# A change to a kernel

A Trainium2 kernel in raw Bass. Each change is traced through the code before it is run; then its result is given, and at the end why.

## The inputs

From the reference program:

~~~python
kernel_name = 'mk_flamingo_gated_d1_seqx_r4_828ff6'
~~~

The reference program's inputs, by name, type and shape:

~~~text
x: float32 [8, 256, 1024]
ctx_4096: float32 [8, 256, 1024]
g_xattn: float32 [1]
g_ffn: float32 [1]
L0_ffn_W: float32 [1024, 1024]
L0_ffn_b: float32 [1024]
L0_ffn_A: float32 [16, 16, 1024]
L0_ffn_B: float32 [16, 1024, 16]
L0_ffn_probs: float32 [16]
~~~

## The kernel

This version passes the check below. Parts that the changes do not touch are left out, as marked.

~~~python
from contextlib import ExitStack
import concourse.bass as bass
from concourse import mybir
F32 = mybir.dt.float32
F32R = mybir.dt.float32r
BF16 = mybir.dt.bfloat16
ALU = mybir.AluOpType
ACT = mybir.ActivationFunctionType
P = 128
BATCH, L, D = 8, 256, 1024
HALF = D // 2
UNITS = 2 * BATCH
TILES = HALF // P
KD = D // P
E, R = 16, 16
TOPK = 11
GONE = -3.0e38
EPS = 1e-5
FC, FS, NC, NS, IDENT = 0, P, 2 * P, 3 * P, 4 * P
MASK, NSIN = IDENT + P, IDENT + P + 1
TABLE = NSIN + 1
CORR, OUT = 0, 2 * L
INVERSE = OUT + 4 * L
T_FILLS = 6
XW_FILLS = 5
P1_STEPS = 4
P2_STEPS = 5
TOP_STEPS = 23
RS_STEPS = (5, 4)
FIX_STEPS = 4
RING = 4
PREPARED_PE = {(-1, "scores"): (0, 2), (-1, "end"): (2, 4), (0, "values"): (4, 8), (0, "scores"): (8, 10),
               (0, "end"): (10, 11), (1, "values"): (11, 16)}
PREPARED_ACT = {(-1, "scores"): (0, 2), (0, "softmax"): (2, 6), (0, "values"): (6, 7), (0, "scores"): (7, 9), (0, "end"): (9, 11),
                (1, "softmax"): (11, 16)}
PREPARED_DVE = {(-1, "end"): (0, 2), (0, "max"): (2, 3), (0, "replaced"): (3, 4), (0, "max again"): (4, 5),
                (0, "replaced again"): (5, 6), (0, "weights"): (6, 7), (0, "scores"): (7, 9), (0, "end"): (9, 11),
                (1, "max"): (11, 12), (1, "replaced"): (12, 13), (1, "max again"): (13, 14),
                (1, "replaced again"): (14, 16)}
def live(v, n):
    return not isinstance(v, int) or 0 <= v < n
def some(v):
    return not isinstance(v, int) or v > 0
def most(v, n):
    return min(v, n) if isinstance(v, int) else v
def blocks(prepared, slot, place):
    return range(*prepared.get((slot, place), (0, 0))) if isinstance(slot, int) else ()
def banks_first(i, s):
    return isinstance(i, int) and s == 0 and i in (0, 1)
def apart(eng, turns):
    eng.sem_inc(turns, 1)
def build(nc, x, ctx_kv, v_last, g_attn, g_ffn, W, bias, A, B, probs, table, inverse, out):
    with ExitStack() as ctx:
        def sb(name, shape, dt=F32):
            return ctx.enter_context(nc.sbuf_tensor(name, shape, dt))
        def sem(name):
            return ctx.enter_context(nc.semaphore(name))
        def whole_and_split(name, shape):
            with nc.sbuf_tensor(name, shape, F32) as whole:
                pass
            return whole, sb(f"{name}_r", shape, F32R)
        tab = sb("tab", [P, TABLE])
        inv_hi, inv_lo = sb("inv_hi", [P, INVERSE], F32R), sb("inv_lo", [P, INVERSE], F32R)
        w_hi = sb("w_hi", [P, KD, D], F32R)
        w_lo = sb("w_lo", [P, KD, D], F32R)
        xr = sb("xr", [P, RING, 2, D])
        qh = sb("qh", [P, 2, HALF])
        vt = sb("vt", [P, 2, D])
        vl = sb("vl", [P, D])
        eq, oq, ev, ov = (sb(n, [P, HALF]) for n in ("eq", "oq", "ev", "ov"))
        QX, QX_r = whole_and_split("QX", [P, 4, HALF])
        WX, WX_r = whole_and_split("WX", [P, 8, HALF])
        Q, Q_cross = QX[:, 0:2, :], QX[:, 2:4, :]
        Wsp, W_cross = WX[:, 0:4, :], WX[:, 4:8, :]
        V = sb("V", [P, 2, 4, HALF])
        wfold = sb("wfold", [P, 2, HALF])
# ... lines 77 to 95 left out
        t_ps, xw_ps, c_ps, fo_ps = (ctx.enter_context(nc.psum_tensor(n, [P, 2, 512], F32))
# ... lines 97 to 99 left out
        spare = [xr[:, 2, :, :].rearrange("p r d -> p (r d)")
                 ] + [WX[:, 4 * a:4 * a + 4, :].rearrange("p k n -> p (k n)") for a in range(2)]
        inv_corr = corr[:, 0:2, :].rearrange("p t l -> p (t l)")
        inv_out = prob[:, :, :].rearrange("p t l -> p (t l)")
        W_rows = [spare[k // 2 % 3][:, k % 2 * D:(k % 2 + 1) * D] for k in range(KD)]
        ident = tab[:, IDENT:IDENT + P]
        mask = tab[:, MASK:MASK + 1]
        ld_tab, ld_x, ld_v, ld_vl, ld_g = (sem(n) for n in ("ld_tab", "ld_x", "ld_v", "ld_vl", "ld_g"))
        ld_B, ld_A, ld_probs, ld_bias = (sem(n) for n in ("ld_B", "ld_A", "ld_probs", "ld_bias"))
        ld_W = [sem(f"ld_W{k}") for k in range(KD)]
        ld_inv, inv_hi_done, inv_lo_done = (sem(n) for n in ("ld_inv", "inv_hi_done", "inv_lo_done"))
        cs_hi, cs_lo, os_hi, os_lo = (sem(n) for n in ("cs_hi", "cs_lo", "os_hi", "os_lo"))
        st_out = [sem("st_lo"), sem("st_hi")]
        g_ready, gbias_ready, consts_ready = (sem(n) for n in ("g_ready", "gbias_ready", "consts_ready"))
# ... lines 114 to 118 left out
        top_step, top_act, exp_done = (sem(n) for n in ("top_step", "top_act", "exp_done"))
        p1_step, p2_step, nyq1, nyq2, fix_step = (sem(n) for n in ("p1_step", "p2_step", "nyq1", "nyq2", "fix_step"))
        sum_done, sq_done, stats_done, mv_done = (sem(n) for n in ("sum_done", "sq_done", "stats_done", "mv_done"))
        rs_step = [sem("rs1_step"), sem("rs2_step")]
# ... lines 123 to 126 left out
        def x_tile(b, r):
            return xr[:, b & (RING - 1), r, :]
        def x_half(b, r, h):
            return xr[:, b & (RING - 1), r, h * HALF:(h + 1) * HALF]
        def all_slots(eng, slot):
            for i in (-1, 0, 1):
                slot(i, 0)
                slot(i, 1)
            with eng.Fori(2, 7) as i:
                slot(i, 0)
                slot(i, 1)
            for i in (7, 8, 9):
                slot(i, 0)
                slot(i, 1)
        @block.sync
        def _(sp):
# ... lines 143 to 167 left out
            def body(i):
                if live(i - 2, BATCH):
                    sp.wait_ge(f_evac, 2 * (i - 2) + 2)
                    apart(sp, sp_turns)
                    sp.dma_start(out[i - 2, 1], x_tile(i - 2, 1)).then_inc(st_out[1], 16)
                if live(i + 1, BATCH):
                    sp.wait_ge(fix_step, FIX_STEPS * (2 * i + 2))
                    sp.wait_ge(ld_vl, 16 * (i + 1))
                    sp.dma_start(vl[:, :], v_last[i + 1].partition_broadcast(P)).then_inc(ld_vl, 16)
                if live(i - 1, BATCH):
                    sp.wait_ge(f_evac, 2 * (i - 1) + 1)
                    apart(sp, sp_turns)
                    sp.dma_start(out[i - 1, 0], x_tile(i - 1, 0)).then_inc(st_out[0], 16)
                if live(i + 2, BATCH):
                    sp.wait_ge(kv_fold, 4 * (i + 2))
                    apart(sp, sp_turns)
                    sp.wait_ge(ld_v, 16 * (i + 2))
                    sp.dma_start(vt[:, :, :], ctx_kv[i + 2]).then_inc(ld_v, 16)
                    if not isinstance(i, int) or i >= 2:
                        for r in range(2):
                            sp.wait_ge(st_out[r], 16 * (i - 1))
                    else:
                        sp.wait_ge(prep_lo, 2 * KD)
                    sp.wait_ge(ld_x, 16 * (i + 2))
# ... lines 192 to 200 left out
            for r in range(2):
                sp.wait_ge(st_out[r], 16 * BATCH)
        @block.tensor
        def _(pe):
            mm = nc.tensor.matmul
            pe.wait_ge(ld_tab, 16)
            def prepare_weights(u, place):
                for n in blocks(PREPARED_PE, u, place):
                    k, q = n // 2, n % 2
                    cols = slice(q * HALF, (q + 1) * HALF)
                    if n == 0:
                        pe.wait_ge(ld_A, 32)
                        pe.wait_ge(pB_done, 2)
                    if n >= 2:
                        pe.wait_ge(prep_sum, n - 1)
                    for a in range(2):
                        last = mm(fo_ps[:, q, :], A_sb[a][:, k * P:(k + 1) * P], pB[:, a, cols],
                                  start=(a == 0), stop=(a == 1))
                    last.then_inc(prep_full, 1)
            def transform(v, fills):
                for k in fills:
                    c, src = ((FC, eq), (FS, oq), (FC, ev), (FS, ov), (NC, ov), (NS, ev))[k]
                    if k >= 2 or some(v):
                        pe.wait_ge(t_evac, T_FILLS * v + k - 1)
                    mm(t_ps[:, k % 2, :], tab[:, c:c + P], src[:, :], start=True, stop=True).then_inc(t_full, 1)
            def slot(i, s):
# ... lines 227 to 238 left out
                if live(u + 1, UNITS):
                    if some(j) and live(j, UNITS):
                        pe.wait_ge(ft_lo, j)
                    pe.wait_ge(q_fold, 2 * (u + 2))
# ... lines 243 to 259 left out
                if live(j, UNITS):
# ... lines 261 to 263 left out
                    for k in range(KD):
                        if k % 4 == 0:
                            pe.wait_ge(ft_hi, 2 * j + k // 4 + 1)
                        for wt in (w_hi, w_lo):
                            for q in range(2):
                                mm(fo_ps[:, q, :], xT_hi[:, k, :], wt[:, k, q * HALF:(q + 1) * HALF],
                                   start=(k == 0 and wt is w_hi), stop=False)
                    pe.wait_ge(ft_lo, j + 1)
                    for q in range(2):
                        for k in range(KD):
                            last = mm(fo_ps[:, q, :], xT_lo[:, k, :], w_hi[:, k, q * HALF:(q + 1) * HALF],
                                      start=False, stop=(k == KD - 1))
                    last.then_inc(f_full, 1)
                prepare_weights(u, "values")
                v = u + 1
                if live(v, UNITS):
                    pe.wait_ge(kv_fold, 2 * (v + 1))
                    if live(j, UNITS):
                        pe.wait_ge(ft_lo, j + 1)
                    transform(v, (2, 3, 4, 5))
                v = u - 1
                if live(v, UNITS):
                    pe.wait_ge(os_hi, 2 * (v + 1))
                    if some(v):
                        pe.wait_ge(x1_step, v)
                    else:
                        pe.wait_ge(inv_hi_done, 2)
                        pe.wait_ge(inv_lo_done, 2)
                        pe.wait_ge(prep_sum, 2 * KD)
                    if live(j, UNITS):
                        pe.wait_ge(f_evac, j + 1)
                    planes = (0, 4, 2, 6)
                    for r in range(2):
                        for k, plane in enumerate(planes):
                            c = OUT + k * L + r * P
                            for basis in (inv_hi, inv_lo):
                                mm(fo_ps[:, r, :], basis[:, c:c + P], WX_r[:, plane + 1, :],
                                   start=(k == 0 and basis is inv_hi), stop=False)
                    pe.wait_ge(os_lo, 2 * (v + 1))
                    for r in range(2):
                        for k, plane in enumerate(planes):
                            c = OUT + k * L + r * P
                            last = mm(fo_ps[:, r, :], inv_hi[:, c:c + P], WX_r[:, plane, :],
                                      start=False, stop=(k == 3))
                    last.then_inc(o_full, 1)
                prepare_weights(u, "scores")
                v = u + 1
                if live(v, UNITS):
                    if isinstance(u, int) and u == -1:
                        pe.wait_ge(inv_hi_done, 1)
                        pe.wait_ge(inv_lo_done, 1)
# ... lines 315 to 317 left out
                    for n in range(2):
                        for t in (2 * n, 2 * n + 1):
                            ps = c_ps[:, n, (t % 2) * L:(t % 2 + 1) * L]
                            cols = slice(t * P, (t + 1) * P)
                            for part in range(2):
                                basis = slice(CORR + part * L, CORR + (part + 1) * L)
                                hi, lo = QX_r[:, 2 * part + 1, cols], QX_r[:, 2 * part, cols]
                                mm(ps, hi, inv_hi[:, basis], start=(part == 0), stop=False)
                                mm(ps, hi, inv_lo[:, basis], start=False, stop=False)
# ... lines 327 to 331 left out
        def _(act):
            def prepare_weights(u, place):
                for n in blocks(PREPARED_ACT, u, place):
                    k, q = n // 2, n % 2
                    cols = slice(q * HALF, (q + 1) * HALF)
                    act.wait_ge(prep_sum, n + 1)
                    nc.scalar.activation(w_hi[:, k, cols], W_rows[k][:, cols], ACT.Copy, scale=g_t[:, 1:2]
                                         ).then_inc(prep_hi, 1)
            def gates():
                act.wait_ge(ld_g, 32)
                nc.scalar.activation(g_t[:, :], g_in[:, :], ACT.Tanh).then_inc(g_ready, 1)
                act.preload_act_table_set("natural_log_exp_and_others")
            def inverse_table():
                act.wait_ge(ld_inv, 32)
                nc.scalar.activation(inv_hi[:, CORR:OUT], inv_corr, ACT.Copy).then_inc(inv_hi_done, 1)
                act.wait_ge(g_ready, 1)
                nc.scalar.activation(inv_hi[:, OUT:INVERSE], inv_out, ACT.Copy, scale=g_t[:, 0:1]
                                     ).then_inc(inv_hi_done, 1)
            def normalize(r, b, j):
                act.wait_ge(rs_step[1], RS_STEPS[1] * (b + 1))
                if some(j):
                    act.wait_ge(ft_full, 2 * j)
                apart(act, act_turns)
                nc.scalar.activation(xhat[:, :], x_tile(b, r), ACT.Identity, bias=shift[1][:, r:r + 1],
                                     scale=rstd[1][:, r:r + 1]).then_inc(xhat_done, 1)
            def copy_spectra(v, fills, h):
                for k in fills:
                    act.wait_ge(t_full, T_FILLS * v + k + 1)
                    if k == 0 and some(v):
                        act.wait_ge(c_full, 2 * v)
                    if k == 2 and some(v - 1):
                        act.wait_ge(p2_step, P2_STEPS * (v - 2) + 2)
                    dst = Q[:, k, :] if k < 2 else V[:, h, k - 2, :]
                    nc.scalar.activation(dst, t_ps[:, k % 2, :], ACT.Copy).then_inc(t_evac, 1)
            def next_rows(i):
                scrap = qh[:, :, :].bitcast(BF16)
                act.wait_ge(ld_x, 16 * (i + 2))
                if some(i + 1):
                    act.wait_ge(q_fold, 4 * (i + 1))
                    act.wait_ge(rs_step[0], RS_STEPS[0] * (i + 1))
                apart(act, act_turns)
                for r in range(2):
                    nc.scalar.activation(scrap[:, r, :], x_tile(i + 1, r), ACT.Identity,
                                         accum_out=row_sum[:, r:r + 1]).then_inc(sum_done, 1)
                act.wait_ge(rs_step[0], RS_STEPS[0] * (i + 1) + 1)
                apart(act, act_turns)
                for r in range(2):
                    nc.scalar.activation(scrap[:, r, :], x_tile(i + 1, r), ACT.Square,
                                         bias=minus_mean[:, r:r + 1],
                                         accum_out=row_sq[:, r:r + 1]).then_inc(sq_done, 1)
            def slot(i, s):
                u = 2 * i + s
                if isinstance(u, int) and u == -1:
                    gates()
                    inverse_table()
                v = u - 1
                if live(v, UNITS):
                    act.wait_ge(xw_full, XW_FILLS * v + 1)
                    nc.scalar.activation(wfold[:, :, :], xw_ps[:, :, :], ACT.Copy).then_inc(xw_evac, 1)
                if s == 1 and live(i - 1, BATCH):
                    normalize(0, i - 1, 2 * (i - 1))
                if live(u + 1, UNITS):
                    copy_spectra(u + 1, (0, 1), 1 - s)
                def copy_weight_spectra(fills):
                    for k in fills:
                        act.wait_ge(xw_full, XW_FILLS * v + k + 2)
                        if k == 0 and some(v):
                            act.wait_ge(o_full, v)
                        elif k == 0:
                            act.wait_ge(prep_lo, 8)
                        nc.scalar.activation(Wsp[:, k, :], xw_ps[:, k % 2, :], ACT.Copy).then_inc(xw_evac, 1)
                j = u - 3
                for f in range(2):
                    if live(v, UNITS):
                        copy_weight_spectra((2 * f, 2 * f + 1))
                    if live(j, UNITS):
                        act.wait_ge(ft_full, 2 * j + f + 1)
                        nc.scalar.activation(xT_hi[:, 4 * f:4 * f + 4, :],
                                             t_ps[:, f, :].rearrange("p (k n) -> p k n", k=4),
                                             ACT.Copy).then_inc(ft_hi, 1)
                prepare_weights(u, "softmax")
                if live(u, UNITS):
                    act.wait_ge(top_step, TOP_STEPS * u + 13)
                    nc.scalar.activation(top_exp[:, :, :], top_rel[:, :, :], ACT.Exp).then_inc(top_act, 1)
                    act.wait_ge(top_step, TOP_STEPS * u + 19)
                    nc.scalar.activation(log_sum[:, :], top_sum[:, :], ACT.Ln).then_inc(top_act, 1)
                    act.wait_ge(top_step, TOP_STEPS * u + 20)
                    for t in range(TILES):
                        nc.scalar.activation(prob[:, t, :], corr[:, t, :], ACT.Exp,
                                             bias=exp_bias[:, t:t + 1]).then_inc(exp_done, 1)
                def round_output_spectra(v):
                    act.wait_ge(nyq2, v + 1)
                    for a in range(2):
                        nc.scalar.activation(WX_r[:, 4 * a + 1:4 * a + 4:2, :], WX[:, 4 * a:4 * a + 4:2, :], ACT.Copy
                                             ).then_inc(os_hi, 1)
                first = banks_first(i, s)
                if not first:
                    if s == 0 and live(i + 1, BATCH):
                        next_rows(i)
                    if live(u - 1, UNITS):
                        round_output_spectra(u - 1)
                prepare_weights(u, "values")
                if live(u + 1, UNITS):
                    copy_spectra(u + 1, (2, 3, 4, 5), 1 - s)
                if first:
                    if live(u - 1, UNITS):
                        round_output_spectra(u - 1)
                    next_rows(i)
                w = u + 2
                if live(w, UNITS):
                    act.wait_ge(rs_step[0], RS_STEPS[0] * (i + 2))
                    if some(w):
                        act.wait_ge(q_fold, 2 * w)
                    apart(act, act_turns)
                    for r in range(2):
                        nc.scalar.activation(qh[:, r, :], x_half(i + 1, r, s), ACT.Identity,
                                             bias=shift[0][:, r:r + 1],
                                             scale=rstd[0][:, r:r + 1]).then_inc(qhat_done, 1)
                v = u + 1
                if live(v, UNITS):
                    act.wait_ge(p1_step, P1_STEPS * (v + 1))
                    nc.scalar.activation(Q_cross[0:1, 0, :], Q[0:1, 1, :], ACT.Copy).then_inc(nyq1, 1)
                    act.wait_ge(nyq1, v + 1)
                    nc.scalar.activation(QX_r[:, 1::2, :], QX[:, 0::2, :], ACT.Copy).then_inc(cs_hi, 1)
                prepare_weights(u, "scores")
                if live(v, UNITS):
                    for n in range(2):
                        act.wait_ge(c_full, 2 * v + n + 1)
                        nc.scalar.activation(corr[:, 2 * n:2 * n + 2, :],
                                             c_ps[:, n, :].rearrange("p (t l) -> p t l", t=2),
                                             ACT.Copy).then_inc(c_evac, 1)
                prepare_weights(u, "end")
                if s == 1 and live(i - 1, BATCH):
                    normalize(1, i - 1, 2 * (i - 1) + 1)
            all_slots(act, slot)
        @block.vector
        def _(dve):
            tt = nc.vector.tensor_tensor
            stt = nc.vector.scalar_tensor_tensor
            def expert_weights():
                dve.wait_ge(ld_probs, 32)
                dve.wait_ge(ld_B, 16)
                for a in range(2):
                    tt(pB[:, a, :], pB[:, a, :], pr[:, a:a + 1].broadcast_to((P, D)), ALU.mult
                       ).then_inc(pB_done, 1)
            def prepare_weights(u, place):
                for n in blocks(PREPARED_DVE, u, place):
                    k, q = n // 2, n % 2
                    rows = W_rows[k][:, q * HALF:(q + 1) * HALF]
                    dve.wait_ge(ld_W[k], 16)
                    dve.wait_ge(prep_full, n + 1)
                    tt(rows, fo_ps[:, q, :], rows, ALU.add).then_inc(prep_sum, 1)
                    for m in ([n - 1] if n >= 1 else []) + ([n] if n == 2 * KD - 1 else []):
                        k, q = m // 2, m % 2
                        cols = slice(q * HALF, (q + 1) * HALF)
                        dve.wait_ge(prep_hi, m + 1)
                        stt(out=w_lo[:, k, cols], in0=W_rows[k][:, cols], scalar=g_t[:, 1:2],
                            in1=w_hi[:, k, cols].bitcast(F32), op0=ALU.mult, op1=ALU.subtract).then_inc(prep_lo, 1)
            def layer_stats(b, h):
                if h == 0 and some(b):
                    dve.wait_ge(mv_done, 2 * b)
                apart(dve, dve_turns)
# ... lines 494 to 502 left out
            def slot(i, s):
                u = 2 * i + s
                base = TOP_STEPS * u
                if live(u, UNITS):
# ... lines 507 to 522 left out
                    dve.wait_ge(top_step, base + 12)
                    tt(top_rel[:, :, :], top[:, :, 0:TOPK], top[:, :, 0:1].broadcast_to((P, TILES, TOPK)),
                       ALU.subtract).then_inc(top_step, 1)
                    nc.vector.memset(top[:, :, TOPK:16], GONE).then_inc(top_step, 1)
                    dve.wait_ge(top_step, base + 14)
# ... lines 528 to 533 left out
                if live(j, UNITS):
                    dve.wait_ge(ft_hi, 2 * j + 2)
                    tt(xT_lo[:, :, :].rearrange("p k n -> p (k n)"), t_ps[:, :, :].rearrange("p f n -> p (f n)"),
                       xT_hi[:, :, :].rearrange("p k n -> p (k n)").bitcast(F32), ALU.subtract).then_inc(ft_lo, 1)
                if live(u, UNITS):
                    dve.wait_ge(top_act, 2 * u + 1)
                    nc.vector.reduce_sum(top_sum[:, :], top_exp[:, :, :], mybir.AxisListType.X
                                         ).then_inc(top_step, 1)
                v = u - 1
                p2 = P2_STEPS * v
                h = 1 - s
                if live(v, UNITS):
                    def pairs(a):
                        return a.rearrange("p (g c) n -> p g c n", g=2)
                    dve.wait_ge(xw_evac, XW_FILLS * (v + 1))
                    dve.wait_ge(fix_step, FIX_STEPS * (v + 1))
                    if some(v):
                        dve.wait_ge(o_full, v)
                    else:
                        dve.wait_ge(prep_lo, 12)
                    tt(pairs(W_cross[:, :, :]), pairs(V[:, h, :, :]), pairs(Wsp[:, :, :])[:, :, ::-1, :],
                       ALU.mult).then_inc(p2_step, 1)
                if live(u, UNITS):
                    dve.wait_ge(top_act, 2 * u + 2)
                    stt(out=exp_bias[:, :], in0=log_sum[:, :], scalar=-1.0, in1=top[:, :, 0],
                        op0=ALU.mult, op1=ALU.subtract).then_inc(top_step, 1)
                if live(v, UNITS):
                    dve.wait_ge(p2_step, p2 + 1)
                    tt(Wsp[:, :, :], V[:, h, :, :], Wsp[:, :, :], ALU.mult).then_inc(p2_step, 1)
                    tt(W_cross[:, 0::2, :], W_cross[:, 0::2, :], W_cross[:, 1::2, :], ALU.subtract
                       ).then_inc(p2_step, 1)
                    dve.wait_ge(p2_step, p2 + 2)
                    stt(out=Wsp[:, 0, :], in0=Wsp[:, 1, :], scalar=mask, in1=Wsp[:, 0, :], op0=ALU.mult,
                        op1=ALU.add).then_inc(p2_step, 1)
                    tt(Wsp[:, 2, :], Wsp[:, 2, :], Wsp[:, 3, :], ALU.add).then_inc(p2_step, 1)
                if live(u, UNITS):
                    dve.wait_ge(exp_done, TILES * (u + 1))
                    stt(out=left[:, :, :], in0=left[:, :, :], scalar=0.95 * GONE, in1=prob[:, :, :],
                        op0=ALU.is_le, op1=ALU.mult).then_inc(top_step, 1)
                    dve.wait_ge(top_step, base + 21)
                    for f, op in enumerate((ALU.add, ALU.subtract)):
                        tt(prob[:, :, f * P:(f + 1) * P], left[:, :, 0:P], left[:, :, L - 1:P - 1:-1],
                           op).then_inc(top_step, 1)
                prepare_weights(u, "weights")
                if live(j, UNITS):
                    b, r = (i - 2, 1) if s == 0 else (i - 1, 0)
                    dve.wait_ge(gb_added, j + 1)
                    dve.wait_ge(f_full, j + 1)
                    tt(x_tile(b, r), x_tile(b, r), fo_ps[:, :, :].rearrange("p q n -> p (q n)"), ALU.add
                       ).then_inc(f_evac, 1)
                v = u + 1
                if live(v, UNITS):
                    p1 = P1_STEPS * v
                    K = V[:, h, 0:2, :]
                    if isinstance(u, int) and u == -1:
                        dve.wait_ge(ld_tab, 16)
                    dve.wait_ge(t_evac, T_FILLS * v + 4)
                    if some(v):
                        dve.wait_ge(c_full, 2 * v)
                    tt(Q_cross[:, :, :], Q[:, :, :], K[:, ::-1, :], ALU.mult).then_inc(p1_step, 1)
                    dve.wait_ge(p1_step, p1 + 1)
                    tt(Q[:, :, :], Q[:, :, :], K, ALU.mult).then_inc(p1_step, 1)
                    tt(Q_cross[:, 0, :], Q_cross[:, 0, :], Q_cross[:, 1, :], ALU.subtract).then_inc(p1_step, 1)
                    dve.wait_ge(p1_step, p1 + 2)
                    stt(out=Q[:, 0, :], in0=Q[:, 1, :], scalar=mask, in1=Q[:, 0, :], op0=ALU.mult, op1=ALU.add
                        ).then_inc(p1_step, 1)
                prepare_weights(u, "scores")
                if isinstance(u, int) and u == -2:
                    expert_weights()
                v = u + 1
                if live(v, UNITS):
                    if isinstance(u, int) and u == -1:
                        dve.wait_ge(inv_hi_done, 2)
                        tt(inv_lo[:, CORR:OUT], inv_corr, inv_hi[:, CORR:OUT].bitcast(F32), ALU.subtract
                           ).then_inc(inv_lo_done, 1)
                        stt(out=inv_lo[:, OUT:INVERSE], in0=inv_out, scalar=g_t[:, 0:1],
                            in1=inv_hi[:, OUT:INVERSE].bitcast(F32), op0=ALU.mult, op1=ALU.subtract
                            ).then_inc(inv_lo_done, 1)
                    dve.wait_ge(cs_hi, v + 1)
                    tt(QX_r[:, 0::2, :], QX[:, 0::2, :], QX_r[:, 1::2, :].bitcast(F32), ALU.subtract
                       ).then_inc(cs_lo, 1)
                prepare_weights(u, "end")
                v = u - 1
                if live(v, UNITS):
                    b = i - 1 if s == 0 else i
                    dve.wait_ge(o_full, v + 1)
                    rows = xr[:, b & (RING - 1), :, h * HALF:(h + 1) * HALF]
                    tt(rows, rows, fo_ps[:, :, :], ALU.add).then_inc(x1_step, 1)
                    dve.wait_ge(x1_step, v + 1)
                    layer_stats(b, h)
            all_slots(dve, slot)
        @block.gpsimd
        def _(pool):
            ptt = nc.gpsimd.tensor_tensor
            for c, value in enumerate((-0.5, EPS, -1.0, float(L), 1.0 / D, -1.0 / D, 1.0)):
                nc.gpsimd.memset(consts[:, c, :], value).then_inc(consts_ready, 1)
            pool.wait_ge(consts_ready, 7)
            one_row = consts[0:1, 6, 0:1].broadcast_to((1, HALF))
            minus_half, eps, minus_one, steps, one_dth, minus_dth = (consts[:, c, :] for c in range(6))
            def query_means(b):
                if some(b):
                    pool.wait_ge(qhat_done, 4 * b)
                pool.wait_ge(sum_done, 2 * (b + 1))
                ptt(minus_mean[:, :], row_sum[:, :], minus_dth, ALU.mult).then_inc(rs_step[0], 1)
            def query_scales(b):
                step, done = rs_step[0], RS_STEPS[0] * b
                pool.wait_ge(sq_done, 2 * (b + 1))
                ptt(var_eps[0][:, :], row_sq[:, :], one_dth, ALU.mult).then_inc(step, 1)
                pool.wait_ge(step, done + 2)
                ptt(var_eps[0][:, :], var_eps[0][:, :], eps, ALU.add).then_inc(step, 1)
                pool.wait_ge(step, done + 3)
                ptt(rstd[0][:, :], var_eps[0][:, :], minus_half, ALU.pow).then_inc(step, 1)
                pool.wait_ge(step, done + 4)
                ptt(shift[0][:, :], minus_mean[:, :], rstd[0][:, :], ALU.mult).then_inc(step, 1)
            def fold_values(w, i, s):
                if some(w):
                    pool.wait_ge(t_full, T_FILLS * w)
                pool.wait_ge(ld_v, 16 * (i + 2))
                kv = [vt[:, r, s * HALF:(s + 1) * HALF] for r in range(2)]
                ptt(ev[:, :], kv[0], kv[1], ALU.add).then_inc(kv_fold, 1)
                ptt(ov[:, :], kv[0], kv[1], ALU.subtract).then_inc(kv_fold, 1)
            def row_scales(b):
                step, done = rs_step[1], RS_STEPS[1] * b
                pool.wait_ge(mv_done, 2 * (b + 1))
                ptt(var_eps[1][:, :], mv[:, :, 1], eps, ALU.add).then_inc(step, 1)
                pool.wait_ge(step, done + 1)
                ptt(rstd[1][:, :], var_eps[1][:, :], minus_half, ALU.pow).then_inc(step, 1)
                pool.wait_ge(step, done + 2)
                ptt(shift[1][:, :], mv[:, :, 0], rstd[1][:, :], ALU.mult).then_inc(step, 1)
                pool.wait_ge(step, done + 3)
                ptt(shift[1][:, :], shift[1][:, :], minus_one, ALU.mult).then_inc(step, 1)
            def gated_bias(b, r, j):
                pool.wait_ge(xhat_done, j + 1)
                ptt(x_tile(b, r), x_tile(b, r), gbias[:, :], ALU.add).then_inc(gb_added, 1)
            def slot(i, s):
                u = 2 * i + s
                if s == 1 and live(i - 1, BATCH):
                    if isinstance(i, int) and i == 1:
                        pool.wait_ge(ld_bias, 16)
                        pool.wait_ge(g_ready, 1)
                        ptt(gbias[:, :], gbias[:, :], g_t[:, 1:2].broadcast_to((P, D)), ALU.mult
                            ).then_inc(gbias_ready, 1)
                        pool.wait_ge(gbias_ready, 1)
                    gated_bias(i - 1, 0, 2 * (i - 1))
                if isinstance(u, int) and u == -2:
                    fold_values(0, i, s)
                scales = s == 0 and live(i + 1, BATCH)
                if scales and not banks_first(i, s):
                    query_means(i + 1)
                v = u - 1
                if live(v, UNITS):
                    pool.wait_ge(p2_step, P2_STEPS * (v + 1))
                    ptt(W_cross[0:1, 0, :], Wsp[0:1, 1, :], one_row, ALU.mult).then_inc(nyq2, 1)
                    for a in range(2):
                        pool.wait_ge(os_hi, 2 * v + a + 1)
                        ptt(WX_r[:, 4 * a:4 * a + 4:2, :], WX[:, 4 * a:4 * a + 4:2, :],
                            WX_r[:, 4 * a + 1:4 * a + 4:2, :].bitcast(F32), ALU.subtract).then_inc(os_lo, 1)
                if scales:
                    if banks_first(i, s):
                        query_means(i + 1)
                    query_scales(i + 1)
                w = u + 2
                if live(w, UNITS):
                    if some(w):
                        pool.wait_ge(t_full, T_FILLS * (w - 1) + 2)
                    pool.wait_ge(qhat_done, 2 * (w + 1))
                    ptt(eq[:, :], qh[:, 0, :], qh[:, 1, :], ALU.add).then_inc(q_fold, 1)
                    ptt(oq[:, :], qh[:, 0, :], qh[:, 1, :], ALU.subtract).then_inc(q_fold, 1)
                if s == 0 and live(i - 1, BATCH):
                    if some(i - 1):
                        pool.wait_ge(xhat_done, 2 * (i - 1))
                    row_scales(i - 1)
                if live(w, UNITS) and not (isinstance(w, int) and w == 0):
                    fold_values(w, i, s)
                v = u + 1
                if live(v, UNITS):
                    h = 1 - s
                    b = i if s == 0 else i + 1
                    cols = slice(h * HALF, (h + 1) * HALF)
                    fix = FIX_STEPS * v
                    pool.wait_ge(ld_vl, 16 * (b + 1))
                    ptt(vl[0:1, cols], vl[0:1, cols], steps[0:1, 0:1].broadcast_to((1, HALF)), ALU.mult
                        ).then_inc(fix_step, 1)
                    pool.wait_ge(fix_step, fix + 1)
                    pool.wait_ge(p1_step, P1_STEPS * (v + 1))
                    ptt(V[0:1, h, 0, :], V[0:1, h, 0, :], vl[0:1, cols], ALU.add).then_inc(fix_step, 1)
                    pool.wait_ge(fix_step, fix + 2)
                    ptt(vl[:, cols], vl[:, cols], tab[:, NSIN:NSIN + 1].broadcast_to((P, HALF)), ALU.mult
                        ).then_inc(fix_step, 1)
                    pool.wait_ge(fix_step, fix + 3)
                    pool.wait_ge(t_evac, T_FILLS * (v + 1))
                    ptt(V[:, h, 3, :], V[:, h, 3, :], vl[:, cols], ALU.add).then_inc(fix_step, 1)
                if s == 1 and live(i - 1, BATCH):
                    gated_bias(i - 1, 1, 2 * (i - 1) + 1)
            all_slots(pool, slot)
def constants():
    import numpy as np
    f = np.arange(P)
    n = f + 0.5
    sine_f = f.copy()
    sine_f[0] = P
    odd = (2 * f + 1) * np.pi / L
    t = np.arange(L)
    rows = np.concatenate([t[:P], t[:P - 1:-1]])
    cos, sin = 2 * np.cos(2 * np.pi * np.outer(f, t) / L), -2 * np.sin(2 * np.pi * np.outer(f, t) / L)
    cos[0], sin[0] = 1.0, (-1.0) ** t
    scale = 1.0 / L
    forward = [
        np.cos(2 * np.pi * np.outer(n, f) / L), np.sin(2 * np.pi * np.outer(n, sine_f) / L),
        np.cos(np.outer(n, odd)), np.sin(np.outer(n, odd)),
        np.eye(P), (f > 0)[:, None], (-1.0 / np.sin(odd / 2) / np.where(f == 0, L, 1))[:, None],
    ]
    inverse = [
        cos * scale, sin * scale,
        cos[:, rows] * scale / 2, sin[:, rows] * scale / 2,
        np.cos(np.outer(odd, rows)) * scale, -np.sin(np.outer(odd, rows)) * scale,
    ]
    return [np.concatenate(t, axis=1).astype(np.float32) for t in (forward, inverse)]
def kernel(**inputs):
    import numpy as np
    import concourse.bacc as bacc
    from concourse.bass_utils import run_bass_kernel_spmd
    def paired(a):
        return np.ascontiguousarray(np.stack([a[:, :P], a[:, :P - 1:-1]], axis=2))
    data = {k: np.asarray(v) for k, v in inputs.items()}
    forward, inverse = constants()
# ... lines 760 to 769 left out
    args = [nc.dram_tensor(k, v.shape, mybir.dt.from_np(v.dtype), kind="ExternalInput").ap()
            for k, v in arrays.items()]
    out = nc.dram_tensor("out", (BATCH, 2, P, D), F32, kind="ExternalOutput").ap()
    build(nc, *args, out)
    r = run_bass_kernel_spmd(nc, [arrays], core_ids=[0])
    got = r.results[0]["out"]
    return np.concatenate([got[:, 0], got[:, 1, ::-1]], axis=1)
~~~

## The check

Each version is built for the chip and then run in the instruction-level simulator with its race detector on. The run must end, and the outputs must be finite and agree with the reference within bounds. A version can fail by a data race, a semaphore race, a deadlock, NaN or inf, wrong values, a read of memory that it has not written, or a refusal by the build. The simulator fills memory that was never written with NaN and refuses most reads of bytes that still belong to an earlier tile.

## Change 1, to the kernel above

~~~diff
--- before.py
+++ after.py
@@ -45,8 +45,6 @@
     return min(v, n) if isinstance(v, int) else v
 def blocks(prepared, slot, place):
     return range(*prepared.get((slot, place), (0, 0))) if isinstance(slot, int) else ()
-def banks_first(i, s):
-    return isinstance(i, int) and s == 0 and i in (0, 1)
 def apart(eng, turns):
     eng.sem_inc(turns, 1)
 def build(nc, x, ctx_kv, v_last, g_attn, g_ffn, W, bias, A, B, probs, table, inverse, out):
@@ -363,8 +361,8 @@
                         act.wait_ge(p2_step, P2_STEPS * (v - 2) + 2)
                     dst = Q[:, k, :] if k < 2 else V[:, h, k - 2, :]
                     nc.scalar.activation(dst, t_ps[:, k % 2, :], ACT.Copy).then_inc(t_evac, 1)
-            def next_rows(i):
-                scrap = qh[:, :, :].bitcast(BF16)
+            scrap = qh[:, :, :].bitcast(BF16)
+            def row_sums(i):
                 act.wait_ge(ld_x, 16 * (i + 2))
                 if some(i + 1):
                     act.wait_ge(q_fold, 4 * (i + 1))
@@ -373,6 +371,7 @@
                 for r in range(2):
                     nc.scalar.activation(scrap[:, r, :], x_tile(i + 1, r), ACT.Identity,
                                          accum_out=row_sum[:, r:r + 1]).then_inc(sum_done, 1)
+            def row_squares(i):
                 act.wait_ge(rs_step[0], RS_STEPS[0] * (i + 1) + 1)
                 apart(act, act_turns)
                 for r in range(2):
@@ -388,8 +387,10 @@
                 if live(v, UNITS):
                     act.wait_ge(xw_full, XW_FILLS * v + 1)
                     nc.scalar.activation(wfold[:, :, :], xw_ps[:, :, :], ACT.Copy).then_inc(xw_evac, 1)
-                if s == 1 and live(i - 1, BATCH):
-                    normalize(0, i - 1, 2 * (i - 1))
+                j = u - 3
+                if live(j, UNITS):
+                    b, r = (i - 2, 1) if s == 0 else (i - 1, 0)
+                    normalize(r, b, j)
                 if live(u + 1, UNITS):
                     copy_spectra(u + 1, (0, 1), 1 - s)
                 def copy_weight_spectra(fills):
@@ -400,7 +401,6 @@
                         elif k == 0:
                             act.wait_ge(prep_lo, 8)
                         nc.scalar.activation(Wsp[:, k, :], xw_ps[:, k % 2, :], ACT.Copy).then_inc(xw_evac, 1)
-                j = u - 3
                 for f in range(2):
                     if live(v, UNITS):
                         copy_weight_spectra((2 * f, 2 * f + 1))
@@ -419,24 +419,27 @@
                     for t in range(TILES):
                         nc.scalar.activation(prob[:, t, :], corr[:, t, :], ACT.Exp,
                                              bias=exp_bias[:, t:t + 1]).then_inc(exp_done, 1)
-                def round_output_spectra(v):
+                if s == 0 and live(i + 1, BATCH):
+                    row_sums(i)
+                v = u - 1
+                if live(v, UNITS):
+                    act.wait_ge(p2_step, P2_STEPS * v + 4)
+                    nc.scalar.activation(WX_r[:, 1:4:2, :], WX[:, 0:4:2, :], ACT.Copy).then_inc(os_hi, 1)
+                    act.wait_ge(p2_step, P2_STEPS * (v + 1))
+                    nc.scalar.activation(W_cross[0:1, 0, :], Wsp[0:1, 1, :], ACT.Copy).then_inc(nyq2, 1)
                     act.wait_ge(nyq2, v + 1)
-                    for a in range(2):
-                        nc.scalar.activation(WX_r[:, 4 * a + 1:4 * a + 4:2, :], WX[:, 4 * a:4 * a + 4:2, :], ACT.Copy
-                                             ).then_inc(os_hi, 1)
-                first = banks_first(i, s)
-                if not first:
-                    if s == 0 and live(i + 1, BATCH):
-                        next_rows(i)
-                    if live(u - 1, UNITS):
-                        round_output_spectra(u - 1)
+                    nc.scalar.activation(WX_r[:, 5:8:2, :], WX[:, 4:8:2, :], ACT.Copy).then_inc(os_hi, 1)
                 prepare_weights(u, "values")
                 if live(u + 1, UNITS):
                     copy_spectra(u + 1, (2, 3, 4, 5), 1 - s)
-                if first:
-                    if live(u - 1, UNITS):
-                        round_output_spectra(u - 1)
-                    next_rows(i)
+                if s == 0 and live(i + 1, BATCH):
+                    row_squares(i)
+                v = u + 1
+                if live(v, UNITS):
+                    act.wait_ge(p1_step, P1_STEPS * (v + 1))
+                    nc.scalar.activation(Q_cross[0:1, 0, :], Q[0:1, 1, :], ACT.Copy).then_inc(nyq1, 1)
+                    act.wait_ge(nyq1, v + 1)
+                    nc.scalar.activation(QX_r[:, 1::2, :], QX[:, 0::2, :], ACT.Copy).then_inc(cs_hi, 1)
                 w = u + 2
                 if live(w, UNITS):
                     act.wait_ge(rs_step[0], RS_STEPS[0] * (i + 2))
@@ -447,12 +450,6 @@
                         nc.scalar.activation(qh[:, r, :], x_half(i + 1, r, s), ACT.Identity,
                                              bias=shift[0][:, r:r + 1],
                                              scale=rstd[0][:, r:r + 1]).then_inc(qhat_done, 1)
-                v = u + 1
-                if live(v, UNITS):
-                    act.wait_ge(p1_step, P1_STEPS * (v + 1))
-                    nc.scalar.activation(Q_cross[0:1, 0, :], Q[0:1, 1, :], ACT.Copy).then_inc(nyq1, 1)
-                    act.wait_ge(nyq1, v + 1)
-                    nc.scalar.activation(QX_r[:, 1::2, :], QX[:, 0::2, :], ACT.Copy).then_inc(cs_hi, 1)
                 prepare_weights(u, "scores")
                 if live(v, UNITS):
                     for n in range(2):
@@ -461,8 +458,6 @@
                                              c_ps[:, n, :].rearrange("p (t l) -> p t l", t=2),
                                              ACT.Copy).then_inc(c_evac, 1)
                 prepare_weights(u, "end")
-                if s == 1 and live(i - 1, BATCH):
-                    normalize(1, i - 1, 2 * (i - 1) + 1)
             all_slots(act, slot)
         @block.vector
         def _(dve):
@@ -560,12 +555,12 @@
                 if live(v, UNITS):
                     dve.wait_ge(p2_step, p2 + 1)
                     tt(Wsp[:, :, :], V[:, h, :, :], Wsp[:, :, :], ALU.mult).then_inc(p2_step, 1)
-                    tt(W_cross[:, 0::2, :], W_cross[:, 0::2, :], W_cross[:, 1::2, :], ALU.subtract
-                       ).then_inc(p2_step, 1)
                     dve.wait_ge(p2_step, p2 + 2)
                     stt(out=Wsp[:, 0, :], in0=Wsp[:, 1, :], scalar=mask, in1=Wsp[:, 0, :], op0=ALU.mult,
                         op1=ALU.add).then_inc(p2_step, 1)
                     tt(Wsp[:, 2, :], Wsp[:, 2, :], Wsp[:, 3, :], ALU.add).then_inc(p2_step, 1)
+                    tt(W_cross[:, 0::2, :], W_cross[:, 0::2, :], W_cross[:, 1::2, :], ALU.subtract
+                       ).then_inc(p2_step, 1)
                 if live(u, UNITS):
                     dve.wait_ge(exp_done, TILES * (u + 1))
                     stt(out=left[:, :, :], in0=left[:, :, :], scalar=0.95 * GONE, in1=prob[:, :, :],
@@ -667,30 +662,28 @@
                 ptt(x_tile(b, r), x_tile(b, r), gbias[:, :], ALU.add).then_inc(gb_added, 1)
             def slot(i, s):
                 u = 2 * i + s
-                if s == 1 and live(i - 1, BATCH):
-                    if isinstance(i, int) and i == 1:
+                j = u - 3
+                if live(j, UNITS):
+                    if isinstance(j, int) and j == 0:
                         pool.wait_ge(ld_bias, 16)
                         pool.wait_ge(g_ready, 1)
                         ptt(gbias[:, :], gbias[:, :], g_t[:, 1:2].broadcast_to((P, D)), ALU.mult
                             ).then_inc(gbias_ready, 1)
                         pool.wait_ge(gbias_ready, 1)
-                    gated_bias(i - 1, 0, 2 * (i - 1))
+                    b, r = (i - 2, 1) if s == 0 else (i - 1, 0)
+                    gated_bias(b, r, j)
                 if isinstance(u, int) and u == -2:
                     fold_values(0, i, s)
                 scales = s == 0 and live(i + 1, BATCH)
-                if scales and not banks_first(i, s):
+                if scales:
                     query_means(i + 1)
                 v = u - 1
                 if live(v, UNITS):
-                    pool.wait_ge(p2_step, P2_STEPS * (v + 1))
-                    ptt(W_cross[0:1, 0, :], Wsp[0:1, 1, :], one_row, ALU.mult).then_inc(nyq2, 1)
                     for a in range(2):
                         pool.wait_ge(os_hi, 2 * v + a + 1)
                         ptt(WX_r[:, 4 * a:4 * a + 4:2, :], WX[:, 4 * a:4 * a + 4:2, :],
                             WX_r[:, 4 * a + 1:4 * a + 4:2, :].bitcast(F32), ALU.subtract).then_inc(os_lo, 1)
                 if scales:
-                    if banks_first(i, s):
-                        query_means(i + 1)
                     query_scales(i + 1)
                 w = u + 2
                 if live(w, UNITS):
@@ -723,8 +716,6 @@
                     pool.wait_ge(fix_step, fix + 3)
                     pool.wait_ge(t_evac, T_FILLS * (v + 1))
                     ptt(V[:, h, 3, :], V[:, h, 3, :], vl[:, cols], ALU.add).then_inc(fix_step, 1)
-                if s == 1 and live(i - 1, BATCH):
-                    gated_bias(i - 1, 1, 2 * (i - 1) + 1)
             all_slots(pool, slot)
 def constants():
     import numpy as np
~~~

### Trace

1. Hunks in order.
 - `banks_first` is deleted.
 - ACT: `next_rows` splits into `row_sums` and `row_squares` (`qh` as scrap, `row_sum`, `row_sq`, `sum_done`, `sq_done`, `rs_step[0]`).
 - ACT: both `normalize` calls go to the slot's start with `j = u - 3` (`xhat`, `xhat_done`, `rs_step[1]`, `ft_full`).
 - ACT: `j` is defined earlier.
 - ACT: `round_output_spectra` becomes a copy of planes 0 and 2, the Nyquist row copy (formerly on Pool), and a copy of planes 4 and 6 (`WX`, `WX_r`, `p2_step`, `nyq2`, `os_hi`).
 - ACT: the `Q_cross`/`QX_r` block goes ahead of the `qhat` block (`p1_step`, `nyq1`, `cs_hi`).
 - DVE: the `W_cross` subtract goes from third to fifth `p2_step` increment.
 - Pool: `gated_bias` goes to the slot's start for both r; the Nyquist multiply is gone, and its `p2_step` wait with it; `query_means` is always early.

2. Index check for `normalize(r, b, j)`. At s=1, j = 2i-2 gives b=i-1, r=0. At s=0, j = 2i-3 = 2(i-2)+1 gives b=i-2, r=1. First trip u=3: j=0, b=0, r=0. Middle, u=8 (i=4): j=5, b=2, r=1. Last, u=18 (i=9, s=0): j=15, b=7, r=1; u=19 gives j=16, not live. Sixteen calls, in the same j order as before. Pool uses the same pairs, so `xhat_done, j + 1` matches.

3. Could `rstd[1]` be overwritten before the later `normalize` for r=1 reads it? Pool's `row_scales(i-1)` in slot (i,0) first waits `xhat_done, 2 * (i - 1)`. For i=4 that is 6, reached by j=5, which ACT now issues at the start of that same slot. Its inputs are `rs_step[1] >= 4*3` (row_scales(2), Pool slot (3,0)) and `ft_full >= 10`, whose index belongs to j=4, the previous unit. No cycle shows in the printed lines, and the read is protected. The PE lines issuing `ft_full` are left out.

4. Is x ready for the early `row_sums` at i=0 and i=1? At i=1 (u=2), `ld_x >= 48` means x[2], which SP issues in body(0) after `prep_lo >= 16` and `kv_fold >= 8`. `prep_lo` reaches 16 in DVE's `(1, "replaced again")`, slot u=1. `kv_fold` 8 comes from w=3, Pool slot u=1. Both belong to slot 1, before ACT's slot-2 `row_sums`, so no cycle appears. At i=0, `ld_x >= 32` is x[1]; its load is in left-out lines, and `prep_lo` gates only x[2] and x[3] in the printed body.

5. Scrap hazards. `row_sums(0)` overwrites `qh` after `q_fold >= 4`, so both readers of w=0 and w=1 are done. `row_squares` waits `rs_step[0] >= 5(i+1)+1`; that increment is `query_means(i+1)`, which waited on `sum_done 2(i+2)`, so the earlier scrap writes are ordered by a chain. The later `qhat` writes wait `rs_step[0] >= 5(i+2)`, after `sq_done`. Closed.

6. Pool's early `query_means` at i=0,1 waits on `sum_done`. ACT's `row_sums` comes before the new `os_hi` work and needs no `os_lo` from this slot, so Pool is released. Closed.

7. The moved Q block. `p1_step >= 4(v+1)` needs DVE's four steps for v=u+1, which wait on `t_evac >= 6v+4` (ACT has already copied the spectra by then) and `c_full 2v`. None needs `qhat` for w=u+2. The `nyq1` copy still precedes the rounding into `QX_r`, with `act.wait_ge(nyq1, v + 1)` between them. Closed.

8. DVE's new order: 1 = `W_cross` product, 2 = `Wsp` product, 3 = `Wsp[0]` with the mask, 4 = `Wsp[2]` sum, 5 = `W_cross` subtract. The subtract needs step 1, covered by `p2_step, p2 + 1`. Threshold 5v+4 is thus exactly when planes 0 and 2 are final: for v=0, 4; for v=7, 39. `copy_spectra`'s wait `P2_STEPS * (v - 2) + 2` concerns the V readers, still steps 1 and 2. The count stays 5 per unit. Closed.

9. The memory behind `WX` and `WX_r`. `whole_and_split` opens `nc.sbuf_tensor(name, shape, F32) as whole`, leaves it at once, then allocates `{name}_r` with the same shape and a 4-byte dtype. The second allocation takes the bytes just released, so plane p of `WX` is plane p of `WX_r`. `Wsp` is planes 0..3 and `W_cross` planes 4..7.

10. The new ACT sequence for v=0 (u=1):
 - `act.wait_ge(p2_step, P2_STEPS * v + 4)`, i.e. 4.
 - `activation(WX_r[:, 1:4:2, :], WX[:, 0:4:2, :], ...)`: writes planes 1 and 3 on all partitions, increments `os_hi`.
 - `act.wait_ge(p2_step, P2_STEPS * (v + 1))`, i.e. 5.
 - `activation(W_cross[0:1, 0, :], Wsp[0:1, 1, :], ...)`: reads plane 1, partition 0.

 Is plane 1 of partition 0 still the Nyquist product? No: the first copy has put the rounded plane 0 there. Before the change the multiply into `W_cross[0:1, 0, :]` came before any rounding, and `nyq2` gated both copies. Step 3 on DVE also read plane 1 through the mask, but finished before threshold 4.

11. Is the write of plane 1 ordered before that read? Both are on ACT, and the only wait between them is on `p2_step`. Its fifth increment is DVE's `W_cross` subtract, whose waits in the block are `p2 + 1` and `p2 + 2`; no DVE line there waits for this `os_hi`. So nothing ties the write's completion to the read. For same-engine dependencies through memory, the Trainium skill calls a wait often required: its stale-read measurement includes a ScalarE accumulator output feeding the next op, and it says the per-op DRAIN does not make a read-after-write safe. The code waits in this situation elsewhere: `act.wait_ge(nyq1, v + 1)` and the `nyq2` wait before the planes 4 and 6 copy. Here a `wait_ge(os_hi, ...)` is absent, so the read overlaps an unordered write. This happens first at u=1 and in every later unit.

12. Remaining places. Pool's a=0 subtract writes planes 0 and 2 after `os_hi >= 2v+1` and reads planes 1 and 3; the Nyquist copy only reads plane 1, so those do not conflict. Planes 5 and 7 are written after `nyq2`; the Nyquist copy writes plane 4 after step 5 has completed. Operands are fp32 on partition 0 for ACT, as the `nyq1` copy already is. `one_row` stays defined though unused.

13. Two consequences come from one place. Even if ACT's order held, on a chip row 0 of plane 4 would take the DC product in place of the Nyquist one, giving wrong values. The unordered write and read of plane 1 is present on every schedule from v=0 and is met during the run, before outputs are compared. The forecast is a data race on `WX` plane 1, with wrong values as the second possibility.

Verdict before the run: it fails with a data race (chance of passing: 3 in 100).

### Result

The version failed with a data race.

~~~text
RaceCondition: Single-core race (core 0)
READ(WX) without proper synchronization with prior op WRITE(WX_r) which is Activation instruction #73, but this READ is only synchronized with Activation instructions through #68.
Prior Instruction I-1719 : ACT Activation wait:S[p2_step]>=4 out=[dt.float32r@WX_r_set+512:[[4096, 128], [1024, 2], [1, 512]]] in=[dt.float32@WX_set:[[4096, 128], [1024, 2], [1, 512]], 0, 1, 0] func=ActivationFunctionType.Copy  update:S[os_hi]++1
Current Instruction I-1721 : ACT Activation wait:S[p2_step]>=5 out=[dt.float32@WX_set+2048:[[4096, 1], [1, 512]]] in=[dt.float32@WX_set+512:[[4096, 1], [1, 512]], 0, 1, 0] func=ActivationFunctionType.Copy  update:S[nyq2]++1
~~~

## Trying a fix

Steps 10 and 11 found this: #73 is the rounding copy into `WX_r` planes 1 and 3, and the `nyq2` copy's READ reaches only #68. The repair must take the Nyquist row, after `p2_step` five, before plane 1 is rounded over; on a chip a wait alone leaves wrong values.

~~~diff
--- before.py
+++ after.py
@@ -424,9 +424,8 @@
                 v = u - 1
                 if live(v, UNITS):
-                    act.wait_ge(p2_step, P2_STEPS * v + 4)
-                    nc.scalar.activation(WX_r[:, 1:4:2, :], WX[:, 0:4:2, :], ACT.Copy).then_inc(os_hi, 1)
                     act.wait_ge(p2_step, P2_STEPS * (v + 1))
                     nc.scalar.activation(W_cross[0:1, 0, :], Wsp[0:1, 1, :], ACT.Copy).then_inc(nyq2, 1)
                     act.wait_ge(nyq2, v + 1)
+                    nc.scalar.activation(WX_r[:, 1:4:2, :], WX[:, 0:4:2, :], ACT.Copy).then_inc(os_hi, 1)
                     nc.scalar.activation(WX_r[:, 5:8:2, :], WX[:, 4:8:2, :], ACT.Copy).then_inc(os_hi, 1)
                 prepare_weights(u, "values")
~~~

The Nyquist copy now reads plane 1 before either rounding, and `nyq2` orders both roundings after it. The fifth `p2_step` protects its write to plane 4 from the subtract. Counts of `os_hi` stay at two per unit, so Pool and PE keep their thresholds. Rounding planes 0 and 2 no longer precedes step five. The remaining risk is a hidden fault in the moved `normalize`, row sums or Q block, whose printed waits appear closed. Chance of passing: 87 in 100.

The patched version passed the check.

The run confirms that with the Nyquist copy first no race is left and the outputs agree, in the simulator; the patched version was not run on a chip. The patch cures the fault. It gives up the early rounding of planes 0 and 2, which now waits for the fifth step. Moving the subtract to fifth place therefore no longer serves that overlap.

## Why change 1 failed

The deciding rule is that, matmul pairs on TensorE apart, a read after a write of the same bytes needs a wait that covers that write, directly or through a chain of waits, even within one engine, where an explicit drain between the two serves too. The simulator's race detector demands it, and the Trainium skill asks for a semaphore in the same case. Before the change, `nyq2` held both rounding copies until Pool had taken the Nyquist row.

A chip could be harmed too: with the write landed, the read takes rounded plane 0 instead of the Nyquist product, and the `p2_step` wait forces neither the old nor the new bytes. The values of the failing version were not run.

The trace in hindsight. The forecast was right, and by the real cause: steps 10 and 11, which decide the case, both hold.

The second fault, the lost Nyquist product, is absent from the patched version, where the rounding copy overwrites plane 1 only after `nyq2`. Step 3 leaned on left-out PE lines and step 4 on left-out loads; the pass supports the moved `normalize` and `row_sums` order in the simulator.

To carry over. When a copy is moved ahead of another reader of an aliased buffer, list the planes it writes under both names and check that each other reader either is ordered before the copy, or is ordered after it by a wait that covers the copy's completion (within one engine an explicit drain serves too), still wants the new bytes and reads them through the name under which the copy wrote them.
